# A change to a kernel

A Trainium2 kernel in raw Bass. Each change is traced through the code before it is run; then its result is given, and at the end why.

## The inputs

From the reference program:

~~~python
kernel_name = 'mk_flamingo_gated_d1_seqx_r4_2591c2'
~~~

The reference program's inputs, by name, type and shape:

~~~text
x: float32 [16, 256, 256]
ctx_1024: float32 [16, 256, 256]
g_xattn: float32 [1]
g_ffn: float32 [1]
L0_xattn_Wq: float32 [256, 256]
L0_xattn_bq: float32 [256]
L0_xattn_Wk: float32 [256, 256]
L0_xattn_bk: float32 [256]
L0_xattn_Wv: float32 [256, 256]
L0_xattn_bv: float32 [256]
L0_xattn_Wo: float32 [256, 256]
L0_xattn_bo: float32 [256]
L0_ffn_Wr: float32 [256, 8]
L0_ffn_br: float32 [8]
L0_ffn_W1: float32 [8, 256, 1024]
L0_ffn_b1: float32 [8, 1024]
L0_ffn_W2: float32 [8, 1024, 256]
L0_ffn_b2: float32 [8, 256]
~~~

## The kernel

This version passes the check below. Parts that the changes do not touch are left out, as marked.

~~~python
from contextlib import ExitStack
import concourse.bass as bass
from concourse import mybir
ALU = mybir.AluOpType
ACT = mybir.ActivationFunctionType
AX = mybir.AxisListType
F32 = mybir.dt.float32
F16 = mybir.dt.float16
BF16 = mybir.dt.bfloat16
I32 = mybir.dt.int32
ds = bass.ds
P = 128
EPS = 1e-5
WSCALE = 256.0
# ... lines 15 to 21 left out
def flamingo(nc, x, ctx_in, g_xattn, g_ffn, Wq, bq, Wk, bk, Wv, bv, Wo, bo, Wr, br, W1, b1, W2, b2, out):
    NB, L, D = x.shape
    E, _, H = W1.shape
    NH, DH = 16, D // 16
    C = L // P
    M = D // P
    HC = H // P
    T = NB * L
    NI = T // P
    SUB = 2
    TS = SUB * P
    NT = (2 * T + E * (TS - 1)) // TS
    NS = NT * SUB
    KR = NTERM * DH
    BIG = 3.0e38
    PAIR = 2 * C
    LISTED = E * T + 8 * TS
    EARLY_PAIRS = 5
    EARLY = -(-(EARLY_PAIRS * PAIR * P * 2 - E * (TS - 1)) // TS)
# ... lines 41 to 46 left out
    with ctx:
# ... lines 48 to 52 left out
        def sb(name, shape, dt, at=None):
            size = 1
            for s in shape[1:]:
                size *= s
            size *= 2 if dt in (F16, BF16) else 4
            size = -(-size // 32) * 32
            where = cursor if at is None else at
            t = nc.alloc_sbuf_tensor_at(name, shape, dt, offset=where[0])
            where[0] += size
            return t
        part_d = {s: [dram(f"{s}_parts{i}", (2, NTERM * P, L), F16) for i in range(2)] for s in "qk"}
        out_rows = out.rearrange("b t d -> (b t) d")
        xn2_d = dram("xn2_rows", (T + 1, D), F32)
# ... lines 66 to 73 left out
        slots = sb("slots", [P, NS, 2], F32)
# ... lines 75 to 115 left out
        gather_idx = [sb(f"gather_idx{i}", [P, SUB], I32) for i in range(2)]
        dest_f = [sb(f"dest_f{i}", [P, SUB], F32) for i in range(2)]
        dest_idx = [sb(f"dest_idx{i}", [P, SUB], I32) for i in range(2)]
        W_KEPT = 6
# ... lines 120 to 122 left out
        late_at = cursor[0]
        A = over
# ... lines 125 to 137 left out
        A[0] = late_at
        wo = sb("wo", [P, M, D], F32, A)
# ... lines 140 to 150 left out
        qs, ks, vaug, at = [], [], [], {}
# ... lines 152 to 165 left out
        cT = sb("cT", [P, M, L], F32, A)
        at["x2T"] = A[0]
        x2T = sb("x2T", [P, M, L], F32, A)
# ... lines 169 to 174 stand in the diff
        wst = [sb(f"wst{i}", [P, M * H // 2], F32, A) for i in range(2)]
        assert A[0] <= nc.sbuf_usable_end, (A[0], nc.sbuf_usable_end)
# ... lines 177 to 183 stand in the diff
        assert end <= at["qk", 1]
        (hh0, hl0), end = over_old(("qk", 1), *((f"{s}0", [P, HC, TS], F16) for s in ("hh", "hl")))
        assert end <= at["v", 1]
        yb, end = over_old(("v", 1), *((f"yb{i}", [P, SUB, D], F32) for i in range(2)))
        assert end <= at["probs"]
        (hh1, hl1), end = over_old("probs", *((f"{s}1", [P, HC, TS], F16) for s in ("hh", "hl")))
        assert end <= at["max"]
# ... lines 191 to 199 stand in the diff
        def bank(i):
            return banks[:, i, :]
        passed = sem("passed")
# ... lines 203 to 236 left out
        st_done, exp_done = sem("st_done"), sem("exp_done")
        av_mm, av_evac = sem("av_mm"), sem("av_evac")
# ... lines 239 to 241 left out
        x1_stored, xn2_stored = sem("x1_stored"), sem("xn2_stored")
        x2T_done, x2T_evac = sem("x2T_done"), sem("x2T_evac")
        lg_done, lg_evac = sem("lg_done"), sem("lg_evac")
        w_full = [sem(f"w_full{i}") for i in range(2)]
        w_hi, w_scaled = sem("w_hi"), sem("w_scaled")
        stage_free = [sem(f"stage_free{i}") for i in range(2)]
        dve_chain = sem("dve_chain")
        late_full = [sem(f"late_full{i}") for i in range(4)]
        late_hi, late_lo = sem("late_hi"), sem("late_lo")
# ... lines 251 to 253 left out
        picked_ready, rank_done, rank_evac = sem("picked_ready"), sem("rank_done"), sem("rank_evac")
        carry_ready, place_ready = sem("carry_ready"), sem("place_ready")
        tokens_ready, list_sent = sem("tokens_ready"), sem("list_sent")
        heads_full, passed_ready, absent_done = sem("heads_full"), sem("passed_ready"), sem("absent_done")
        counted, table_ready = sem("counted"), sem("table_ready")
        slots_full = [sem(f"slots_full{i}") for i in range(2)]
        idx_ready, dest_ready = sem("idx_ready"), sem("dest_ready")
        xg_full = [sem(f"xg_full{i}") for i in range(2)]
        gT_done, xh_ready, xl_ready = sem("gT_done"), sem("xh_ready"), sem("xl_ready")
        h_done, hid_ready, hh_ready, hl_ready = sem("h_done"), sem("hid_ready"), sem("hh_ready"), sem("hl_ready")
# ... lines 264 to 267 left out
        def hold(eng, s, v):
            eng.wait_ge(s, v)
            if not isinstance(v, int):
                eng.sem_inc(passed, 1)
        def wait(eng, s, v):
# ... lines 273 to 286 stand in the diff
        def parts_of(m):
            maxima = within(m, 0, NB - 1)
            ahead = within(m, 0, NB - 2)
            turns = within(m, 0, NB - 3)
            attention = within(m, 1, NB)
            post = within(m, 2, NB + 1)
# ... lines 293 to 296 left out
        def lists_at(m, par, first):
            return par == first % 2 and within(m, first, NB + 1)
# ... lines 299 to 301 left out
        def tiles(eng, step, extra, chain=None, per_step=0):
# ... lines 303 to 314 left out
        def there(j, ahead=0):
            return not isinstance(j, int) or 0 <= j + ahead < NT
# ... lines 317 to 325 stand in the diff
            if w == 0:
                return W1[e, half * P:(half + 1) * P, :]
            return W2[e, half * H // 2:(half + 1) * H // 2, :].rearrange("(c p) n -> p c n", p=P)
# ... lines 329 to 332 left out
        def _(sp):
            def load_x(n, t, par):
                wait(sp, xn_ready, 2 * (n - 1))
                sp.dma_start(xin[par][:], x_rows[n]).then_inc(xin_full[par], 16)
                wait(sp, ctxT_done, n - 1)
                sp.dma_start(cin[par][:], ctx_rows[n]).then_inc(cin_full[par], 16)
# ... lines 339 to 346 left out
            def load_part(n, par, name, h):
                stored, dst, full = (k_stored, ks, ks_full) if name == "k" else (q_stored, qs, qs_full)
                wait(sp, st_done, 8 * (n - 2) + 4 * (h + 1))
                hold(sp, stored, 16 * NTERM * (n + 1))
                for m in range(2):
                    a = HALF_ROWS * m
                    sp.dma_start(dst[par][a:a + KR, 4 * h:4 * h + 4, :],
                                 part_d[name][par][m].rearrange("(r h) t -> r h t", h=8)[:, 4 * h:4 * h + 4, :]).then_inc(full[h], 16)
            def max_row(n, par, s):
                hold(sp, nm_evac, 2 * n + s + 1)
# ... lines 357 to 365 stand in the diff
                wait(sp, x1_ready, 2 * n)
                sp.dma_start(xres[:], x_rows[n]).then_inc(xres_full, 16)
# ... lines 368 to 371 left out
            sp.dma_start(oT[E * HC:E * HC + M, 0, 0:P], bv.rearrange("(m p) -> m p", p=P)).then_inc(bias_rows, 16)
            sp.dma_start(oT[0:E * HC, 0, 0:P], b1.rearrange("e (c p) -> (e c) p", p=P)).then_inc(bias_rows, 16)
            for dst, w in ((cn, Wk), (x1b, Wq), (wv, Wv)):
                sp.dma_start(dst[:], w.rearrange("(m p) n -> p m n", p=P)).then_inc(qkv_full, 16)
            for dst, w in ((wo, Wo), (wr, Wr)):
                sp.dma_start(dst[:], w.rearrange("(m p) n -> p m n", p=P)).then_inc(consts, 16)
# ... lines 378 to 383 stand in the diff
            sp.wait_ge(row_const_ready, 1)
            for i in range(2):
# ... lines 386 to 388 left out
            for name in "kq":
                store_part(0, 0, name)
                for h in range(2):
# ... lines 392 to 403 stand in the diff
                base = sp.value_load(tile_base[0:1, j:j + 1], min_val=0, max_val=LISTED - TS)
                sp.dma_start(slots[:, j * SUB:(j + 1) * SUB, :],
                             list_d[ds(base, TS), :].rearrange("(s p) v -> p s v", p=P)).then_inc(slots_full[j % 2], 16)
# ... lines 407 to 429 stand in the diff
                    load_part(m + 1, 1 - par, "k", 0)
                if maxima:
# ... lines 432 to 439 stand in the diff
                        wait(sp, stage_free[w], 2 * (t - 1) + par + 1)
                        if w == 0:
                            src = W1[ds(e, 1), par * P:(par + 1) * P, :].rearrange("e p n -> p (e n)")
                        else:
# ... lines 444 to 463 stand in the diff
            for j in range(EARLY, NT):
                slot_load(j)
# ... lines 466 to 468 left out
        def _(pool):
            for i in range(2):
                pool.sem_inc(stage_free[i], 1)
# ... lines 472 to 498 left out
            def norm2(n):
                inverse_root(n, 1)
                wait(pool, xn2_stored, 16 * n)
                wait(pool, x2T_done, n)
                normalize(n, x1b, xn2b, 1, xn2_ready)
            def residual(n):
                hold(pool, xres_full, 16 * (n + 1))
                if isinstance(n, int) and n == 0:
                    hold(pool, obias_ready, 1)
                nc.gpsimd.tensor_tensor(xres[:], xres[:], out_bias[:].unsqueeze(1).broadcast_to([P, C, D]),
                                        ALU.add).then_inc(xb_ready, 1)
# ... lines 510 to 527 left out
            def tokens(q):
                wait(pool, list_sent, 16 * 2 * PAIR * q)
                for kk in range(2):
                    ins = nc.gpsimd.tensor_copy(entry[:, kk, :, 0], tok4[:])
                ins.then_inc(tokens_ready, 1)
                hold(pool, tokens_ready, 2 * q + 1)
                nc.gpsimd.tensor_scalar(tok4[:], tok4[:], float(PAIR * P), None, ALU.add).then_inc(tokens_ready, 1)
            def enlist(q, kk):
                if kk == 0:
                    hold(pool, place_ready, q + 1)
                    hold(pool, gate_ready, q + 1)
                    hold(pool, tokens_ready, 2 * q + 2)
# ... lines 540 to 545 stand in the diff
                if post:
                    residual(m - 2)
                listing = lists_at(m, par, LEAD + 1)
                if listing:
                    tokens(t - 2)
                if turns:
# ... lines 552 to 571 stand in the diff
                    hold(pool, dest_ready, j + 1)
                    if isinstance(j, int) and j == 0:
                        hold(pool, x1_stored, 16 * NB)
                    wait(pool, y_sent[1 - par], 16 * SUB * (lap + par))
                else:
# ... lines 577 to 594 stand in the diff
                if there(j, -2):
# ... lines 596 to 603 stand in the diff
        @block.scalar
        def _(act):
# ... lines 606 to 611 left out
            nc.scalar.activation(bias_col[:].rearrange("p i m -> p (i m)"), banks[:, 7, E * HC:E * HC + 3 * M], ACT.Copy).then_inc(biases_ready, 1)
            nc.scalar.activation(b1_col[:], banks[:, 7, 0:E * HC], ACT.Copy, scale=HSCALE).then_inc(biases_ready, 1)
            act.wait_ge(biases_ready, 2)
            act.wait_ge(pool_ready, 1)
            nc.scalar.activation(qk_col[:].rearrange("p i m -> p (i m)"), bias_col[:, 1:3, :].rearrange("p i m -> p (i m)"),
                                 ACT.Copy, scale=QSCALE).then_inc(biases_ready, 1)
# ... lines 618 to 620 left out
            def norm_T(n):
                act.wait_ge(xT_done, n + 1)
                wait(act, q_done, n)
                nc.scalar.activation(xnT[:].rearrange("p m t -> p (m t)"), bank(4), ACT.Copy).then_inc(xT_evac, 1)
            def context_T(n, par):
                act.wait_ge(ctxT_done, n + 1)
                wait(act, v_done, n - 1)
                nc.scalar.activation(ctxT[par][:].rearrange("p m t -> p (m t)"), bank(5), ACT.Copy).then_inc(ctxT_evac, 1)
# ... lines 629 to 639 left out
            def values(n, par):
                act.wait_ge(v_done, n + 1)
                wait(act, av_mm, 8 * (n - 1))
# ... lines 643 to 645 left out
            def max_row(n, s):
                act.wait_ge(nm_done, 2 * n + s + 1)
                wait(act, row_full[s], 32 * n)
                nc.scalar.activation(negmax_row[s][:], banks[0:8, 6 - (1 - s), 0:L], ACT.Copy, scale=1.0 / ROWC).then_inc(nm_evac, 1)
            def attended_T(n):
                act.wait_ge(cT_done, n + 1)
                wait(act, o_done, n)
                nc.scalar.activation(cT[:].rearrange("p m t -> p (m t)"), bank(5), ACT.Copy).then_inc(cT_evac, 1)
            def norm2_T(n):
                act.wait_ge(x2T_done, n + 1)
                wait(act, lg_done, n)
                nc.scalar.activation(x2T[:].rearrange("p m t -> p (m t)"), bank(6), ACT.Copy).then_inc(x2T_evac, 1)
            def late_high(i):
                e, w, half = LATE[i]
                act.wait_ge(late_full[stage_no[i]], 16 * stage_lap[i])
# ... lines 661 to 667 left out
                elif i == 4:
                    act.wait_ge(q_done, NB)
# ... lines 670 to 675 stand in the diff
            act.wait_ge(biases_ready, 3)
            context_T(0, 0)
# ... lines 678 to 680 left out
            context_T(1, 1)
            norm_T(1)
# ... lines 683 to 689 stand in the diff
                    nc.scalar.activation(weight_at(e, w, 0, half * HALF, (half + 1) * HALF), wst[w][:], ACT.Copy,
                                         scale=WSCALE).then_inc(w_hi, 1)
                def exp(v):
                    n = m - 1
                    act.wait_ge(st_done, 8 * n + v + 1)
                    wait(act, av_mm, 8 * n + v - 1)
                    nc.scalar.activation(probs[v % 2][:].rearrange("p h t -> p (h t)"),
                                         banks[:, 2:4, :].rearrange("p b t -> p (b t)"),
                                         ACT.Exp, scale=float(DH) ** -0.5 / QSCALE / QSCALE).then_inc(exp_done, 1)
                def copy_out(g):
                    n = m - 1
                    act.wait_ge(av_mm, 8 * n + 2 * g + 2)
                    if g == 0:
                        wait(act, tok_done, 2 * n)
                    nc.scalar.activation(oT[:, g, :], banks[:, 7, 0:L], ACT.Copy).then_inc(av_evac, 1)
                for v in range(8):
# ... lines 706 to 731 left out
                    elif v == 6:
                        if turns:
# ... lines 734 to 739 stand in the diff
                        late_high(late_at_step[v])
                if attention:
                    copy_out(3)
# ... lines 743 to 761 stand in the diff
                                               ACT.Relu, bias=b1_col[:, ds(e * HC + c, 1)], scale=HSCALE / WSCALE / WSCALE)
                ins.then_inc(hid_ready, 1)
            def step(j, t, i):
# ... lines 765 to 774 left out
                    norm2_T(NB - 1)
                elif isinstance(j, int) and j == 2:
# ... lines 777 to 790 stand in the diff
        def _(dve):
            chain = [0, 0]
            def link(ins):
                chain[0] += 1
                ins.then_inc(dve_chain, 1)
                dve.wait_ge(dve_chain, chain[0] + chain[1])
# ... lines 797 to 799 left out
            def settle():
                dve.wait_ge(dve_chain, chain[0] + chain[1])
# ... lines 802 to 825 left out
            def attended(n, c):
                dve.wait_ge(tok_done, 2 * n + c + 1)
                rows = bank(5 + c).rearrange("p (h w) -> p h w", w=32)
# ... lines 829 to 831 left out
                nc.vector.tensor_tensor(cn[:, c, :].rearrange("p (h d) -> p h d", d=DH), rows[:, :, 0:DH],
                                        recip[c][:].unsqueeze(2).broadcast_to([P, NH, DH]), ALU.mult).then_inc(cn_ready, 1)
            def residual(n):
                dve.wait_ge(o_done, n + 1)
                dve.wait_ge(xb_ready, n + 1)
                wait(dve, x1_stored, 16 * n)
                for c in range(C):
                    nc.vector.scalar_tensor_tensor(out=x1b[:, c, :], in0=banks[:, 6, c * D:(c + 1) * D], scalar=tanh_x[:],
                                                   in1=xres[:, c, :], op0=ALU.mult, op1=ALU.add).then_inc(x1_ready, 1)
# ... lines 841 to 844 left out
            def router(n, par, at_bank=5):
                dve.wait_ge(lg_done, n + 1)
                nc.vector.tensor_tensor(logits[:, par * C:(par + 1) * C, :], banks[:, at_bank, 0:C * E].rearrange("p (c e) -> p c e", e=E),
                                        br_b[:].unsqueeze(1).broadcast_to([P, C, E]), ALU.add).then_inc(lg_evac, 1)
# ... lines 849 to 922 left out
            def carry_on(q):
                settle()
                dve.wait_ge(rank_done, q + 1)
                nc.vector.tensor_tensor(carry[:], carry[:], csum[:], ALU.add).then_inc(carry_ready, 1)
            def places(q):
                dve.wait_ge(rank_done, q + 1)
                if isinstance(q, int) and q == EARLY_PAIRS or isinstance(q, int) and q == NB // 2 - 1:
                    nc.vector.tensor_copy(e_cnt[:], banks[:, 5, PAIR * E:(PAIR + 1) * E]).then_inc(counted, 1)
                nc.vector.tensor_tensor(place_e[:], banks[:, 5, 0:PAIR * E].rearrange("p (i e) -> p i e", e=E),
                                        region_e[:].unsqueeze(1).broadcast_to([P, PAIR, E]), ALU.add).then_inc(rank_evac, 1)
            def choose_place(q):
                dve.wait_ge(rank_evac, q + 1)
                mark(nc.vector.tensor_tensor(chosen[:], onehot[:], place_e[:].unsqueeze(1).broadcast_to([P, 2, PAIR, E]), ALU.mult))
            def sum_place():
                settle()
                mark(nc.vector.tensor_reduce(place_f[:], chosen[:], AX.X, ALU.add))
            def whole_place(q):
                settle()
                wait(dve, list_sent, 16 * 2 * PAIR * q)
                nc.vector.tensor_copy(place_i[:], place_f[:]).then_inc(place_ready, 1)
            def gate_sum(q):
                dve.wait_ge(gexp_ready, q + 1)
                mark(nc.vector.tensor_scalar(share[:], gexp[:], 1.0, None, ALU.add))
            def gate_share():
                settle()
                mark(nc.vector.reciprocal(share[:], share[:]))
            def gate_first(q):
                settle()
                wait(dve, list_sent, 16 * 2 * PAIR * q)
                mark(nc.vector.tensor_scalar(entry[:, 0, :, 1], share[:], tanh_f[:], None, ALU.mult))
            def gate_second():
                settle()
                nc.vector.tensor_tensor(entry[:, 1, :, 1], entry[:, 0, :, 1], gexp[:], ALU.mult).then_inc(gate_ready, 1)
# ... lines 956 to 961 left out
            def tile_table(first, n):
# ... lines 963 to 968 left out
                nc.vector.tensor_copy(tile_expert[:, first:first + n], te_sum[0:1, 0:n]).then_inc(table_ready, 1)
            def early_table():
# ... lines 971 to 973 left out
                nc.vector.scalar_tensor_tensor(out=tile_base[:, 0:EARLY], in0=tile_no[0:1, 0:EARLY], scalar=float(TS), in1=tb_sum[0:1, 0:EARLY],
                                               op0=ALU.mult, op1=ALU.add).then_inc(table_ready, 1)
# ... lines 976 to 978 left out
            def later_table():
# ... lines 980 to 987 left out
                nc.vector.scalar_tensor_tensor(out=tile_base[:, EARLY:NT], in0=tile_no[0:1, 0:LATER], scalar=float(TS), in1=tb_sum[0:1, :],
                                               op0=ALU.mult, op1=ALU.add).then_inc(table_ready, 1)
# ... lines 990 to 998 left out
                link(nc.vector.tensor_tensor(filler[:], filler[:], many[:], ALU.mult))
                link(nc.vector.scalar_tensor_tensor(out=filler[:], in0=filler[:], scalar=-float(T), in1=absent[:], op0=ALU.add, op1=ALU.add))
# ... lines 1001 to 1007 stand in the diff
                        places(q)
                    if w == 1 and ahead:
# ... lines 1010 to 1069 left out
                            pick(q)
                    elif w == 6:
                        if splits:
# ... lines 1073 to 1092 stand in the diff
                nc.vector.scalar_tensor_tensor(out=xl[par][:].rearrange("p m t -> p (m t)"), in0=bank(4 + par), scalar=WSCALE,
                                               in1=xh[par][:].rearrange("p m t -> p (m t)"), op0=ALU.mult,
                                               op1=ALU.subtract).then_inc(xl_ready, 1)
            def cut_hidden(j, par, half):
                dve.wait_ge(hid_ready, 4 * j + 2 * (half + 1))
                if half == 0:
                    wait(dve, y_done, SUB * (j - 1))
# ... lines 1100 to 1103 left out
            def listed_top(q):
                top_value(q, 0)
                top_equal(q, 0)
                top_numbers()
                top_first()
                top_onehot(0)
                hide_top(q)
                top_value(q, 1)
                top_equal(q, 1)
                top_numbers()
                top_first()
                top_onehot(1)
# ... lines 1116 to 1139 stand in the diff
                dve.wait_ge(y_done, SUB * j + s + 1)
                if s == 0:
                    wait(dve, y_sent[par], 16 * SUB * lap)
                    dve.wait_ge(slots_full[par], 16 * (lap + 1))
# ... lines 1144 to 1146 left out
                link(nc.vector.scalar_tensor_tensor(out=yb[par][:, s, :], in0=banks[:, 6 + s, 0:D], scalar=1.0 / HSCALE / WSCALE,
                                                    in1=b2_b[:, ds(e, 1), :].rearrange("p e d -> p (e d)"), op0=ALU.mult, op1=ALU.add))
                link(nc.vector.scalar_tensor_tensor(out=yb[par][:, s, :], in0=banks[:, 6 + s, D:2 * D], scalar=1.0 / HSCALE / WSCALE,
# ... lines 1150 to 1156 stand in the diff
                    e = dve.value_load(tile_expert[0:1, ds(j - 1, 1)], min_val=0, max_val=E - 1)
# ... lines 1158 to 1183 stand in the diff
        @block.tensor
        def _(pe):
            pe.wait_ge(pool_ready, 1)
# ... lines 1187 to 1258 left out
            def scores(n, par, v_):
# ... lines 1260 to 1267 left out
                ins.then_inc(st_done, 1)
            def attend(n, par, v_):
# ... lines 1270 to 1276 left out
                    ins = nc.tensor.matmul(banks[32 * j:32 * j + 32, 7, 0:L], vaug[par][:, c, 8 * (j // 2) + 2 * g + j % 2, :],
                                           probs[v_ % 2][:, j, :], start=(c == 0), stop=(c == C - 1))
                ins.then_inc(av_mm, 1)
            def turn_out(n, c):
                if c == 0:
                    pe.wait_ge(av_evac, 4 * (n + 1))
                    wait(pe, lg_evac, n)
                else:
                    pe.wait_ge(nm_evac, 2 * NB if isinstance(n, int) and n == NB - 1 else 2 * (n + 2))
                for g in range(4):
                    ins = nc.tensor.transpose(bank(5 + c).rearrange("p (m g x) -> p m g x", m=2, g=4)[:, :, g, :],
                                              oT[:, g, c * P:(c + 1) * P], ident[:])
                ins.then_inc(tok_done, 1)
# ... lines 1290 to 1303 left out
            def router(n, rank_of=None, at=5):
                pe.wait_ge(x2T_evac, n + 1)
                if within(n, 0, NB - 5):
                    pe.wait_ge(ctxT_evac, n + 5)
                if rank_of is not None:
                    pe.wait_ge(rank_evac, rank_of + 1)
                for c in range(C):
                    for m in range(M):
                        ins = nc.tensor.matmul(banks[:, at, c * E:(c + 1) * E], x2T[:, m, c * P:(c + 1) * P], wr[:, m, :],
                                               start=(m == 0), stop=(m == M - 1))
                ins.then_inc(lg_done, 1)
            def ranks(q):
# ... lines 1316 to 1331 left out
            def gathered_T(j, lap, par):
                pe.wait_ge(xg_full[par], 16 * SUB * (lap + 1))
                wait(pe, xl_ready, j - 1)
# ... lines 1335 to 1337 left out
                ins.then_inc(gT_done, 1)
            def first(j, par, e, c):
                if c == 0:
                    pe.wait_ge(xl_ready, j + 1)
                if c % 2 == 0:
                    wait(pe, hid_ready, 4 * (j - 1) + c // 2 + 1)
                dst = banks[:, c // 2, c % 2 * TS:(c % 2 + 1) * TS]
                for m in range(M):
                    a = m * H + c * P
                    hi, lo = weight_at(e, 0, 0, a, a + P), weight_at(e, 0, 1, a, a + P)
                    nc.tensor.matmul(dst, hi, xh[par][:, m, :], start=(m == 0), stop=False)
                    nc.tensor.matmul(dst, hi, xl[par][:, m, :], start=False, stop=False)
                    ins = nc.tensor.matmul(dst, lo, xh[par][:, m, :], start=False, stop=(m == M - 1))
                if c % 2 == 1:
                    ins.then_inc(h_done, 1)
            def second(j, par, e, s, c):
                if c == 0:
                    pe.wait_ge(hl_ready, 2 * (j + 1))
                    wait(pe, y_ready, SUB * (j - 1) + s + 1)
# ... lines 1357 to 1377 left out
            def body(t, par):
                m = 2 * t + par
                maxima, ahead, turns, attention, post, weights, splits, judged = parts_of(m)
                for u in range(8):
# ... lines 1382 to 1420 left out
                        attend(m - 1, 1 - par, u)
                    if u == 6 and isinstance(m, int) and m == NB:
# ... lines 1423 to 1429 stand in the diff
                            pe.wait_ge(nm_evac, 2 * m + 1)
# ... lines 1431 to 1451 stand in the diff
                    e1 = pe.value_load(tile_expert[0:1, ds(j + 1, 1)], min_val=0, max_val=E - 1)
                if there(j, -1):
                    e2 = pe.value_load(tile_expert[0:1, ds(j - 1, 1)], min_val=0, max_val=E - 1)
# ... lines 1455 to 1463 stand in the diff
                    if there(j, -1):
                        for k in range(SUB):
# ... lines 1466 to 1473 stand in the diff
                    router(NB - 1, None, 7)
                elif isinstance(j, int) and j == TILE_LEAD - 1:
                    pe.wait_ge(table_ready, 4)
                    pe.wait_ge(xl_ready, TILE_LEAD + 2)
# ... lines 1478 to 1498 left out
~~~

## The check

Each version is built for the chip and then run in the instruction-level simulator with its race detector on. The run must end, and the outputs must be finite and agree with the reference within bounds. A version can fail by a data race, a semaphore race, a deadlock, NaN or inf, wrong values, a read of memory that it has not written, or a refusal by the build. The simulator fills memory that was never written with NaN and refuses most reads of bytes that still belong to an earlier tile.

## Change 1, to the kernel above

~~~diff
--- before.py
+++ after.py
@@ -169,6 +169,8 @@
         xres = sb("xres", [P, C, D], F32, A)
         x1b = sb("x1b", [P, C, D], F32, A)
         xn2b = sb("xn2b", [P, C, D], F32, A)
+        at["raw"] = A[0]
+        raw = [sb(f"raw{i}", [P, M * H // 2], F32, A) for i in range(2)]
         wst_at = (nc.sbuf_usable_end - 2 * (M * H // 2) * 4) // 64 * 64
         assert A[0] <= wst_at, (A[0], wst_at)
         A[0] = wst_at
@@ -177,7 +179,6 @@
         def over_old(name, *tensors):
             here = [at[name]]
             return [sb(n, shape, dt, here) for n, shape, dt in tensors], here[0]
-        raw, _ = over_old(("qk", 0), *((f"raw{i}", [P, M * H // 2], F32) for i in range(2)))
         hid, end = over_old(("qk", 0), *((f"hid{i}", [P, HC // 2, TS], F32) for i in range(2)))
         assert end <= at["v", 0]
         xg, end = over_old(("v", 0), *((f"xg{i}", [P, SUB, D], F32) for i in range(2)))
@@ -191,9 +192,9 @@
         hh, hl = [hh0, hh1], [hl0, hl1]
         (b2_b,), end = over_old("max", ("b2_b", [P, E, D], F32))
         assert end <= at["x2T"]
-        at["wst"], at["wo"] = wst_at, late_at
-        (xh0, xl0, xh1, xl1), end = over_old("wst", *((f"{s}{i}", [P, M, TS], F16) for i in range(2) for s in ("xh", "xl")))
-        assert end <= wst_at + M * H // 2 * 4
+        at["wo"] = late_at
+        (xh0, xl0, xh1, xl1), end = over_old("raw", *((f"{s}{i}", [P, M, TS], F16) for i in range(2) for s in ("xh", "xl")))
+        assert end <= at["raw"] + M * H // 2 * 4
         xh, xl = [xh0, xh1], [xl0, xl1]
         (passed_by,), end = over_old("wo", ("passed_by", [P, E, P], BF16))
         banks = ctx.enter_context(nc.psum_tensor("banks", [P, 8, 512], F32))
@@ -273,14 +274,14 @@
             if isinstance(v, int) and v <= 0:
                 return
             hold(eng, s, v) if eng.engine in HOLDS else eng.wait_ge(s, v)
-        LEAD, TILE_LEAD = 4, 6
+        LEAD, TILE_LEAD = 4, 8
         def bodies(eng, body):
             for m in range(LEAD):
                 body(m // 2, m % 2)
-            with eng.Fori(LEAD // 2, NB // 2 - 1) as t:
+            with eng.Fori(LEAD // 2, NB // 2 - 2) as t:
                 body(t, 0)
                 body(t, 1)
-            for m in range(NB - 2, NB + 1):
+            for m in range(NB - 4, NB + 1):
                 body(m // 2, m % 2)
         def within(m, first, last):
             return not isinstance(m, int) or first <= m <= last
@@ -317,9 +318,9 @@
         def weight_at(e, w, part, a, b):
             return wall[:, ds(e, 1), w, part, a:b].rearrange("p e n -> p (e n)")
         LATE = [(e, w, half) for w in range(2) for e in range(W_KEPT, E) for half in range(2)]
-        stage = [wst[0], wst[1], wst[0], wst[1], wst[0], wst[1], raw[0], raw[1]]
-        stage_no = [0, 1, 0, 1, 0, 1, 2, 3]
-        stage_lap = [1, 1, 2, 2, 3, 3, 1, 1]
+        stage = [raw[0], raw[1], wst[0], wst[1]] * 2
+        stage_no = [0, 1, 2, 3] * 2
+        stage_lap = [1] * 4 + [2] * 4
         assert len(LATE) == len(stage)
         HALF = M * H // 2
         def weight_rows(e, w, half):
@@ -357,9 +358,10 @@
                 for m in range(2):
                     a = HALF_ROWS * m + KR
                     sp.dma_start(qs[par][a:a + 1, 4 * s:4 * s + 4, :], negmax_row[s][4 * m:4 * m + 4, :]).then_inc(row_full[s], 16)
-            def results(n):
+            def result_rows(n):
                 hold(sp, x1_ready, 2 * (n + 1))
                 sp.dma_start(out_rows[ds(n * L, L), :].rearrange("(c p) d -> p c d", p=P), x1b[:]).then_inc(x1_stored, 16)
+            def norm_rows(n):
                 hold(sp, xn2_ready, 2 * (n + 1))
                 sp.dma_start(xn2_d[ds(n * L, L), :].rearrange("(c p) d -> p c d", p=P), xn2b[:]).then_inc(xn2_stored, 16)
             def residual(n):
@@ -378,6 +380,7 @@
             sp.dma_start(bo_b[:], bo.partition_broadcast(P)).then_inc(consts, 16)
             sp.dma_start(br_b[:], br.partition_broadcast(P)).then_inc(consts, 16)
             load_x(1, 0, 1)
+            load_x(2, 1, 0)
             sp.dma_start(xn2_d[T:T + 1, :], x[0, 0:1, :]).then_inc(idle_listed, 16)
             sp.wait_ge(idle_ready, 1)
             sp.dma_start(list_d.rearrange("(p k) v -> p (k v)", p=P), probs[1][:].rearrange("p h t -> p (h t)")[:, 0:2 * IDLE_AT]).then_inc(idle_listed, 16)
@@ -392,12 +395,10 @@
                     load_part(0, 0, name, h)
             def late_load(i):
                 e, w, half = LATE[i]
-                if i < 2:
-                    hold(sp, stage_free[i], 2 * W_KEPT + 1)
-                elif i < 6:
-                    hold(sp, late_lo, i - 1)
-                else:
-                    hold(sp, st_done, 8 * (NB - 1))
+                if i in (2, 3):
+                    hold(sp, stage_free[i - 2], 2 * W_KEPT + 1)
+                elif i >= 4:
+                    hold(sp, late_lo, i - 3)
                 sp.dma_start(stage_view(stage[i], w), weight_rows(e, w, half)).then_inc(late_full[stage_no[i]], 16)
             def slot_load(j):
                 wait(sp, slots_full[j % 2], 16 * (j // 2))
@@ -407,23 +408,14 @@
             def body(t, par):
                 m = 2 * t + par
                 maxima, ahead, turns, attention, post, weights, splits, judged = parts_of(m)
-                if turns:
-                    load_x(m + 2, t + 1, par)
-                if maxima and within(m, 1, NB):
-                    load_part(m, par, "k", 1)
-                    load_part(m, par, "q", 1)
                 if attention:
                     max_row(m - 1, 1 - par, 1)
-                if post:
-                    residual(m - 2)
+                if isinstance(m, int) and m == NB - 2:
+                    late_load(0)
+                    late_load(1)
                 if isinstance(m, int) and m == NB - 1:
-                    late_load(2)
-                    late_load(3)
-                if isinstance(m, int) and m == NB:
-                    hold(sp, table_ready, 2)
-                    hold(sp, list_sent, 16 * 2 * PAIR * EARLY_PAIRS)
-                    for j in range(4):
-                        slot_load(j)
+                    late_load(4)
+                    late_load(5)
                 if ahead:
                     store_part(m + 1, 1 - par, "k")
                     store_part(m + 1, 1 - par, "q")
@@ -432,8 +424,27 @@
                     max_row(m, par, 0)
                 if ahead:
                     load_part(m + 1, 1 - par, "q", 0)
+                if within(m, 0, NB - 4):
+                    load_x(m + 3, t, 1 - par)
+                if isinstance(m, int) and m == NB - 1:
+                    hold(sp, table_ready, 2)
+                    hold(sp, list_sent, 16 * 2 * PAIR * EARLY_PAIRS)
+                    for j in range(2):
+                        slot_load(j)
+                    late_load(6)
+                    late_load(7)
                 if post:
-                    results(m - 2)
+                    result_rows(m - 2)
+                if within(m, 1, NB):
+                    residual(m - 1)
+                if ahead:
+                    load_part(m + 1, 1 - par, "k", 1)
+                    load_part(m + 1, 1 - par, "q", 1)
+                if isinstance(m, int) and m == NB:
+                    for j in range(2, 6):
+                        slot_load(j)
+                if post:
+                    norm_rows(m - 2)
                 if weights:
                     for w in range(2):
                         e = t - 1
@@ -444,20 +455,15 @@
                             src = W2[ds(e, 1), par * H // 2:(par + 1) * H // 2, :].rearrange("e (c p) n -> p (e c) n", p=P)
                         sp.dma_start(stage_view(wst[w], w), src).then_inc(w_full[w], 16)
                 if isinstance(m, int) and m == NB - 2:
-                    late_load(0)
-                    late_load(1)
-                if isinstance(m, int) and m == NB - 1:
-                    late_load(4)
-                    late_load(5)
-                    late_load(6)
-                    late_load(7)
+                    late_load(2)
+                    late_load(3)
             bodies(sp, body)
-            residual(NB - 1)
-            for j in range(4, EARLY):
+            for j in range(6, EARLY):
                 slot_load(j)
             hold(sp, o_done, NB)
             sp.dma_start(b2_b[:].rearrange("p e d -> p (e d)"), b2.rearrange("e d -> (e d)").partition_broadcast(P)).then_inc(b2_full, 16)
-            results(NB - 1)
+            result_rows(NB - 1)
+            norm_rows(NB - 1)
             hold(sp, list_sent, 16 * 2 * NI)
             sp.dma_start(heads[:], list_d[0:E * T, :].rearrange("(e t) v -> t e v", e=E)[0:P]).then_inc(heads_full, 16)
             hold(sp, table_ready, 4)
@@ -540,6 +546,16 @@
                 for i in range(PAIR):
                     nc.gpsimd.indirect_dma_start(list_d, bass.IndirectOffsetOnAxis(place_i[:, kk, i:i + 1], 0),
                                                  entry[:, kk, i, :], None).then_inc(list_sent, 16)
+            def gather(j, lap, par):
+                hold(pool, slots_full[par], 16 * (lap + 1))
+                wait(pool, xg_full[par], 16 * SUB * lap)
+                nc.gpsimd.tensor_copy(gather_idx[par][:].unsqueeze(2), slots[:, ds(j * SUB, SUB), 0:1]).then_inc(idx_ready, 1)
+                hold(pool, idx_ready, j + 1)
+                wait(pool, gT_done, j - 1)
+                rows = xn2_d[0:EARLY_PAIRS * 2 * L, :] if isinstance(j, int) and j < EARLY else xn2_d
+                for s in range(SUB):
+                    nc.gpsimd.indirect_dma_start(xg[par][:, s, :], None, rows,
+                                                 bass.IndirectOffsetOnAxis(gather_idx[par][:, s:s + 1], 0)).then_inc(xg_full[par], 16)
             def body(t, par):
                 m = 2 * t + par
                 maxima, ahead, turns, attention, post, weights, splits, judged = parts_of(m)
@@ -552,20 +568,15 @@
                     norm1(m + 2, par)
                 if post:
                     norm2(m - 2)
+                if isinstance(m, int) and m == NB - 1:
+                    hold(pool, av_mm, 8 * (NB - 1))
+                    hold(pool, xn2_stored, 16 * EARLY_PAIRS * 2)
+                    gather(0, 0, 0)
+                    gather(1, 0, 1)
                 if listing:
                     enlist(t - 2, 0)
                     enlist(t - 2, 1)
             bodies(pool, body)
-            def gather(j, lap, par):
-                hold(pool, slots_full[par], 16 * (lap + 1))
-                wait(pool, xg_full[par], 16 * SUB * lap)
-                nc.gpsimd.tensor_copy(gather_idx[par][:].unsqueeze(2), slots[:, ds(j * SUB, SUB), 0:1]).then_inc(idx_ready, 1)
-                hold(pool, idx_ready, j + 1)
-                wait(pool, gT_done, j - 1)
-                rows = xn2_d[0:EARLY_PAIRS * 2 * L, :] if isinstance(j, int) and j < EARLY else xn2_d
-                for s in range(SUB):
-                    nc.gpsimd.indirect_dma_start(xg[par][:, s, :], None, rows,
-                                                 bass.IndirectOffsetOnAxis(gather_idx[par][:, s:s + 1], 0)).then_inc(xg_full[par], 16)
             def scatter(j, par, s, lap):
                 hold(pool, y_ready, SUB * j + s + 1)
                 if s == 0:
@@ -577,18 +588,11 @@
                     hold(pool, y_sent[par], 16 * (SUB * lap + 1))
                 nc.gpsimd.indirect_dma_start(out_rows, bass.IndirectOffsetOnAxis(dest_idx[par][:, s:s + 1], 0),
                                              yb[par][:, s, :], None, compute_op=ALU.add).then_inc(y_sent[par], 16)
-            hold(pool, av_mm, 8 * (NB - 1))
-            hold(pool, xn2_stored, 16 * EARLY_PAIRS * 2)
-            gather(0, 0, 0)
-            gather(1, 0, 1)
             residual(NB - 1)
-            tokens(NB // 2 - 2)
             gather(2, 1, 0)
             norm2(NB - 1)
             gather(3, 1, 1)
-            enlist(NB // 2 - 2, 0)
-            enlist(NB // 2 - 2, 1)
-            tokens(NB // 2 - 1)
+            tokens(NB // 2 - 2)
             def step(j, t, i):
                 if there(j, 2) and not (isinstance(j, int) and j < 2):
                     gather(j + 2, t + 1, i)
@@ -596,8 +600,12 @@
                     scatter(j - 2, i, 1, t - 1)
                 if there(j, -1):
                     scatter(j - 1, 1 - i, 0, t + (i - 1) // 2)
-                if isinstance(j, int) and j in (3, 4):
-                    enlist(NB // 2 - 1, j - 3)
+                if isinstance(j, int) and j in (2, 3):
+                    enlist(NB // 2 - 2, j - 2)
+                if isinstance(j, int) and j == 3:
+                    tokens(NB // 2 - 1)
+                if isinstance(j, int) and j in (4, 5):
+                    enlist(NB // 2 - 1, j - 4)
                 if isinstance(j, int) and j == TILE_LEAD - 1:
                     hold(pool, xn2_stored, 16 * NB)
             tiles(pool, step, 2)
@@ -670,6 +678,13 @@
                     act.wait_ge(v_done, NB)
                 nc.scalar.activation(wall[:, e, w, 0, half * HALF:(half + 1) * HALF], stage[i][:], ACT.Copy,
                                      scale=WSCALE).then_inc(late_hi, 1)
+            def high_x(j, par):
+                act.wait_ge(gT_done, j + 1)
+                if isinstance(j, int) and j == 0:
+                    act.wait_ge(late_lo, 5)
+                wait(act, h_done, 4 * (j - 1))
+                nc.scalar.activation(xh[par][:].rearrange("p m t -> p (m t)"), bank(4 + par), ACT.Copy,
+                                     scale=WSCALE).then_inc(xh_ready, 1)
             def spread(q):
                 act.wait_ge(diff_ready, q + 1)
                 nc.scalar.activation(gexp[:], diff[:], ACT.Exp).then_inc(gexp_ready, 1)
@@ -683,7 +698,7 @@
             def body(t, par):
                 m = 2 * t + par
                 maxima, ahead, turns, attention, post, weights, splits, judged = parts_of(m)
-                late_at_step = {NB - 1: {0: 0, 1: 1, 6: 2, 7: 3}, NB: {2: 4, 3: 5, 4: 6, 5: 7}}.get(m, {}) if isinstance(m, int) else {}
+                late_at_step = {NB - 1: {0: 0, 1: 1, 3: 2, 4: 3, 6: 4, 7: 5}, NB: {0: 6, 1: 7}}.get(m, {}) if isinstance(m, int) else {}
                 def high(w):
                     e, half = split_at(t, par)
                     act.wait_ge(w_full[w], 16 * (2 * e + half + 1))
@@ -734,6 +749,8 @@
                             context_T(m + 2, par)
                             norm_T(m + 2)
                     elif v == 7:
+                        if isinstance(m, int) and m == NB:
+                            high_x(0, 0)
                         if post:
                             norm2_T(m - 2)
                     if v in late_at_step:
@@ -743,19 +760,10 @@
                 if lists_at(m, par, LEAD):
                     spread(t - 2)
             bodies(act, body)
-            def high_x(j, par):
-                act.wait_ge(gT_done, j + 1)
-                if isinstance(j, int) and j == 0:
-                    act.wait_ge(late_lo, 6)
-                wait(act, h_done, 4 * (j - 1))
-                nc.scalar.activation(xh[par][:].rearrange("p m t -> p (m t)"), bank(4 + par), ACT.Copy,
-                                     scale=WSCALE).then_inc(xh_ready, 1)
             def relu(j, e, b):
                 half = b // 2
                 if b % 2 == 0:
                     wait(act, hl_ready, 2 * (j - 1) + half + 1)
-                if isinstance(j, int) and j == 0 and b == 0:
-                    act.wait_ge(late_lo, len(LATE))
                 act.wait_ge(h_done, 4 * j + b + 1)
                 for c in (2 * b, 2 * b + 1):
                     ins = nc.scalar.activation(hid[half][:, c % (HC // 2), :], banks[:, b, c % 2 * TS:(c % 2 + 1) * TS],
@@ -777,14 +785,12 @@
                     spread(NB // 2 - 1)
                 elif isinstance(j, int) and j == TILE_LEAD - 1:
                     act.wait_ge(table_ready, 4)
-            high_x(0, 0)
             act.wait_ge(table_ready, 2)
             e = act.value_load(tile_expert[0:1, 0:1], min_val=0, max_val=E - 1)
             relu(0, e, 0)
-            relu(0, e, 1)
             attended_T(NB - 1)
-            relu(0, e, 2)
-            relu(0, e, 3)
+            for b in range(1, 4):
+                relu(0, e, b)
             high_x(1, 1)
             tiles(act, step, 0)
         @block.vector
@@ -1001,7 +1007,7 @@
             def body(t, par):
                 m = 2 * t + par
                 maxima, ahead, turns, attention, post, weights, splits, judged = parts_of(m)
-                late_at_step = {NB - 1: {1: 0, 2: 1, 7: 2}, NB: {0: 3, 3: 4, 4: 5, 5: 6, 6: 7}}.get(m, {}) if isinstance(m, int) else {}
+                late_at_step = {NB - 1: {1: 0, 2: 1, 4: 2, 5: 3, 7: 4}, NB: {0: 5, 1: 6, 2: 7}}.get(m, {}) if isinstance(m, int) else {}
                 listing, gating, q = lists_at(m, par, LEAD), lists_at(m, par, LEAD + 1), t - 2
                 for w in range(8):
                     if gating and w == 0:
@@ -1073,20 +1079,20 @@
                             low(1, t, par)
                     if w in late_at_step:
                         late_low(late_at_step[w])
-                    if isinstance(m, int) and m == NB - 1 and w == 6:
+                    if isinstance(m, int) and m == NB - 1 and w == 3:
                         early_table()
             PER_LAP = 2 * (1 + 1 + 2) + (5 + 1 + 5 + 1 + 1 + 1) + 3
             dve.wait_ge(iota_ready, 1)
             for m in range(LEAD):
                 body(m // 2, m % 2)
-            with dve.Fori(LEAD // 2, NB // 2 - 1) as t:
+            with dve.Fori(LEAD // 2, NB // 2 - 2) as t:
                 chain[1] = (t - LEAD // 2) * PER_LAP
                 was = chain[0]
                 body(t, 0)
                 body(t, 1)
                 assert chain[0] == was + PER_LAP, (chain, was)
-            chain[0], chain[1] = was + (NB // 2 - 1 - LEAD // 2) * PER_LAP, 0
-            for m in range(NB - 2, NB + 1):
+            chain[0], chain[1] = was + (NB // 2 - 2 - LEAD // 2) * PER_LAP, 0
+            for m in range(NB - 4, NB + 1):
                 body(m // 2, m % 2)
             def low_x(j, par):
                 dve.wait_ge(xh_ready, j + 1)
@@ -1116,24 +1122,23 @@
                 spacing(q)
                 pick(q)
             low_x(0, 0)
-            n, q = NB - 1, NB // 2 - 2
-            places(q)
-            router(n - 1, 0)
+            n = NB - 1
             attended(n, 0)
             attended(n, 1)
-            choose_place(q)
+            router(n - 1, 0, 7)
             cut_hidden(0, 0, 0)
-            sum_place()
             residual(n)
             norm2_stats(n)
-            whole_place(q)
-            gate_sum(q)
-            gate_share()
-            gate_first(q)
-            gate_second()
-            carry_on(q)
             cut_hidden(0, 0, 1)
             low_x(1, 1)
+            def entries(q):
+                choose_place(q)
+                sum_place()
+                whole_place(q)
+                gate_sum(q)
+                gate_share()
+                gate_first(q)
+                gate_second()
             def result(j, lap, par, s, e):
                 if isinstance(j, int) and j == 0 and s == 0:
                     dve.wait_ge(b2_full, 16)
@@ -1150,7 +1155,6 @@
                                                     in1=yb[par][:, s, :], op0=ALU.mult, op1=ALU.add))
                 nc.vector.tensor_scalar(yb[par][:, s, :], yb[par][:, s, :], slots[:, ds(j * SUB + s, 1), 1:2].rearrange("p a b -> p (a b)"), None,
                                         ALU.mult).then_inc(y_ready, 1)
-            q = NB // 2 - 1
             def step(j, t, i):
                 fixed = isinstance(j, int)
                 if there(j, -1):
@@ -1158,26 +1162,21 @@
                     result(j - 1, t + (i - 1) // 2, 1 - i, 0, e)
                 if there(j, 2):
                     low_x(j + 2, i)
-                if fixed and j == 2:
-                    places(q)
-                    choose_place(q)
-                    sum_place()
-                    whole_place(q)
-                    gate_sum(q)
+                if fixed and j in (0, 2):
+                    places(NB // 2 - 2 + j // 2)
                 if there(j, -1):
                     result(j - 1, t + (i - 1) // 2, 1 - i, 1, e)
-                if fixed and j == 2:
-                    gate_share()
-                    gate_first(q)
-                    gate_second()
-                if fixed and j == 3:
+                if fixed and j in (1, 3):
+                    entries(NB // 2 - 2 + j // 2)
+                if fixed and j == 4:
                     later_table()
                 if there(j, 1):
                     for half in range(2):
                         cut_hidden(j + 1, 1 - i, half)
                 if fixed and j == 0:
                     router(NB - 1, 1, 7)
-                    listed_top(q)
+                    carry_on(NB // 2 - 2)
+                    listed_top(NB // 2 - 1)
                 elif fixed and j == TILE_LEAD - 1:
                     fillers()
             tiles(dve, step, 1, chain, 2 * SUB + 1)
@@ -1423,7 +1422,7 @@
                         gathered_T(0, 0, 0)
                     if u == 7 and post:
                         norm2_T(m - 2)
-                    if u == 7 and lists_at(m, par, LEAD):
+                    if u == 7 and lists_at(m, par, LEAD) and within(m, 0, NB - 1):
                         if turns:
                             pe.wait_ge(ctxT_evac, m + 3)
                         elif maxima:
@@ -1431,21 +1430,21 @@
                         ranks(t - 2)
             bodies(pe, body)
             n = NB - 1
-            router(n - 1, NB // 2 - 2)
+            turn_out(n, 0)
+            turn_out(n, 1)
+            router(n - 1, None, 7)
             pe.wait_ge(table_ready, 2)
             pe.wait_ge(late_lo, len(LATE))
             e = pe.value_load(tile_expert[0:1, 0:1], min_val=0, max_val=E - 1)
             first(0, 0, e, 0)
             first(0, 0, e, 1)
-            turn_out(n, 0)
-            turn_out(n, 1)
-            for c in range(2, 6):
-                first(0, 0, e, c)
             attended_T(n)
-            first(0, 0, e, 6)
-            first(0, 0, e, 7)
+            first(0, 0, e, 2)
+            first(0, 0, e, 3)
             output(n, 0)
             output(n, 1)
+            for c in range(4, HC):
+                first(0, 0, e, c)
             gathered_T(1, 0, 1)
             def step(j, t, i):
                 if there(j, 1):
@@ -1455,9 +1454,9 @@
                 if isinstance(j, int) and j == 1:
                     pe.wait_ge(x2T_evac, NB)
                     pe.wait_ge(lg_evac, NB)
-                elif isinstance(j, int) and j == 2:
-                    pe.wait_ge(xl_ready, 4)
-                    ranks(NB // 2 - 1)
+                if isinstance(j, int) and j in (0, 2):
+                    pe.wait_ge(xl_ready, j + 2)
+                    ranks(NB // 2 - 2 + j // 2)
                 for c in range(HC):
                     if there(j, 1):
                         first(j + 1, 1 - i, e1, c)
@@ -1466,8 +1465,8 @@
                             n = SUB * c + k
                             second(j - 1, 1 - i, e2, n // HC, n % HC)
                     if there(j, 2) and c == HC // 2:
-                        if isinstance(j, int) and j == 3:
-                            pe.wait_ge(rank_evac, NB // 2)
+                        if isinstance(j, int) and j in (1, 3):
+                            pe.wait_ge(rank_evac, NB // 2 - 1 + j // 2)
                         gathered_T(j + 2, t + 1, i)
                 if isinstance(j, int) and j == 0:
                     norm2_T(NB - 1)
~~~

### Trace

1. Hunks in order.
 - `raw0/1` get their own bytes before `wst_at`; `xh/xl` move from `wst` onto `raw`.
 - `TILE_LEAD` goes 6 to 8. The runtime loop ends at `NB // 2 - 2`, and static bodies run from `NB - 4`.
 - `stage`, `stage_no` and `stage_lap` are reordered over four stages.
 - SP: `results` is split into `result_rows` and `norm_rows`; `load_x` runs one block further ahead; late loads, slot loads and residual loads move earlier.
 - Pool: `gather(0)` and `gather(1)` move into body NB-1; `enlist` and `tokens` for pair NB/2-2 move into the steps.
 - ACT: `high_x(0, 0)` moves into body NB; late highs are re-timed; the `late_lo` wait leaves `relu`; `attended_T` follows `relu(0, e, 0)`.
 - DVE: late lows and `early_table` are re-timed; the tail is reordered; `entries` is new; `carry_on` moves into step 0.
 - PE: body NB loses `ranks`; the tail begins with both `turn_out` calls, then `router(n - 1, None, 7)`; `ranks` moves to steps 0 and 2.

2. Sizes. Bank 6 holds `c * D:(c + 1) * D` for C columns, and `turn_out` fixes M = 2, so D = 256. `h_done` rises by 4 a tile, so HC = 8 and H = 1024. A `raw` tensor is 2·1024/2·4 = 4096 B. Each `xh`/`xl` is 2·256·2 = 1024 B, and four make 4096 B, so the assertion `end <= at["raw"] + M * H // 2 * 4` holds with equality. The region grows by 8 KiB; the cursor's total is in lines left out.

3. Does `xh0` overwrite a stage still being read? `raw0` serves late pieces 0 and 4. `high_x` at j = 0 waits `late_lo` 5, so low parts 0 to 4 are done, and each follows its high part. Piece 5 uses `raw1`, beyond the four tensors. Nothing is overwritten too soon.

4. Late loads. Pieces 0 and 1 load with no wait into bytes that are now dedicated. Pieces 2 and 3 hold `stage_free[i - 2]` at 13. Pieces 4 to 7 hold `late_lo` 1 to 4, the piece four earlier on the same stage. `stage_lap` gives 16, then 32. In body NB-1 SP holds `late_lo` 1 and 2 (DVE w = 1, 2), then `table_ready` 2 (w = 3), then 3 and 4 (w = 4, 5). The printed SP work after those holds serves later stages, so no cycle shows here.

5. `load_x(m + 3, t, 1 - par)` waits `xn_ready` 2(m + 2), which covers block m + 1, the earlier user of that parity of `xin`. The last trip is m = NB-4, loading block NB-1. Body 12 is static when NB = 16. These waits match the buffers.

6. `xres`: the SP call is now `residual(m - 1)` in body m, with `wait(sp, x1_ready, 2 * n)` for n = m - 1. That is reached by DVE `residual(m - 2)` in body m, so the old contents have been read. Body NB loads block NB-1, which replaces the removed tail call.

7. `gather(0)` in body NB-1: `xg` lies over `vaug[0]`, whose last reader is `attend(NB - 2)`. `hold(pool, av_mm, 8 * (NB - 1))` covers it. The slot loads for tiles 0 and 1 are issued in SP's same body. The hold on `xn2_stored` covers the ten early blocks that `rows` names. These close.

8. PE tail, first instruction: what does `turn_out(n, 0)` wait for, with n = NB-1? The unchanged function reads `pe.wait_ge(av_evac, 4 * (n + 1))` and then `wait(pe, lg_evac, n)`. The value NB-1 is positive, so `wait` does not return early.
 - The only printed increment of `lg_evac` is in DVE's `router`, `.then_inc(lg_evac, 1)`, once per block. A count of NB-1 means the routers of blocks 0 to NB-2 have been evacuated.
 - The router of block NB-2 is the tail's own: PE `router(n - 1, None, 7)` and DVE `router(n - 1, 0, 7)`. DVE's waits `lg_done` NB-1.
 - PE now issues `turn_out(n, 0)`, `turn_out(n, 1)`, then that router. The wait precedes the matmuls whose evacuation must satisfy it.

9. Could the body already have supplied that count? PE's router for block NB-2 waits `x2T_evac` NB-1, which comes from ACT's `norm2_T(m - 2)` at v = 7 of body NB, the very end of the bodies. Both engines then call that router in the tail, and block NB-1's router follows in step 0. The `lg_done, n + 1` numbering makes the tail call number NB-1. Before it `lg_evac` is NB-2. For NB = 16 the wait asks for 15 and the count stands at 14.

10. Could DVE run ahead and supply it? DVE's new tail is `low_x(0, 0)`, `attended(n, 0)`, `attended(n, 1)`, then `router(n - 1, 0, 7)`. `attended(n, 0)` waits `tok_done` 2n + 1, which `turn_out(n, 0)` has not raised. Even without that, `dve.wait_ge(lg_done, n + 1)` inside the router needs PE's later matmuls. The old tail issued `router(n - 1, NB // 2 - 2)` before `turn_out`, and DVE's router before `attended`, so the same wait could be met. The new order closes a cycle: PE waits for DVE's router, DVE waits for PE's `turn_out`. The Trainium skill's TensorE page says that engine pulls only weight loads ahead, while its matmuls start in program order; that offers no way past this wait.

11. Later places. In DVE step 0, `places(NB // 2 - 2)` runs, then `carry_on` and `listed_top(NB // 2 - 1)`, whose `top_onehot(0)` and `top_onehot(1)` take no pair number. Step 1 then calls `entries(NB // 2 - 2)`, where `choose_place` multiplies `onehot[:]` by `place_e`. Unless the left-out body of `top_onehot` writes elsewhere, pair NB/2-2 would be placed by the next pair's choice and the list would be wrong. The bank 5 hand-over itself reads sound: `ranks` waits `xl_ready` 2 and 4, and `gathered_T(3)` and `gathered_T(5)` wait `rank_evac` 7 and 8 for NB = 16.

12. Weighing. The `onehot` order is a probable wrong value, but it lies beyond the PE tail. The wait for `lg_evac` NB-1 ahead of `router(NB - 2)` comes earlier and fails on every schedule, because each engine takes its own stream in order. The space total and the start-up lines cannot be checked from the print. The forecast is that the run stops with PE at `turn_out(NB - 1, 0)` and DVE at `attended(NB - 1, 0)`, each waiting on the other.

Verdict before the run: it deadlocks (chance of passing: 3 in 100).

### Result

The version deadlocked.

~~~text
DeadlockException: Deadlock detected!
simulate(): machine quiescent with 40 timeline(s) still parked — deadlock:
  core 0 I-12888: parked on SemWait { wait: SyncWait { sync_type: semaphore, id: 211, ant_name: Some("h_done"), wait_mode: sem_ge_imm, wait_value: Some(1), wait_reg: None }, receive_overhead_ns: 4 }
  core 0 I-1798: parked on SemWait { wait: SyncWait { sync_type: semaphore, id: 122, ant_name: Some("var_ready1"), wait_mode: sem_ge_imm, wait_value: Some(16), wait_reg: None }, receive_overhead_ns: 35 }
  core 0 I-5015: parked on SemWait { wait: SyncWait { sync_type: semaphore, id: 156, ant_name: Some("tok_done"), wait_mode: sem_ge_imm, wait_value: Some(31), wait_reg: None }, receive_overhead_ns: 7 }
  core 0 I-8009: parked on SemWait { wait: SyncWait { sync_type: semaphore, id: 169, ant_name: Some("lg_evac"), wait_mode: sem_ge_imm, wait_value: Some(15), wait_reg: None }, receive_overhead_ns: 29 }
[cut]
~~~

## Trying a fix

Steps 8 to 10: PE parks on `lg_evac` 15, DVE on `tok_done` 31, in the cut message. Bank 5 last held router NB-3, so the tail `turn_out` needs only NB-2. Step 11: `entries(NB // 2 - 2)` must precede `listed_top`, which likely overwrites `onehot`.

~~~diff
--- before.py
+++ after.py
@@ -1167,6 +1167,6 @@
                 if there(j, -1):
                     result(j - 1, t + (i - 1) // 2, 1 - i, 1, e)
-                if fixed and j in (1, 3):
-                    entries(NB // 2 - 2 + j // 2)
+                if fixed and j == 3:
+                    entries(NB // 2 - 1)
                 if fixed and j == 4:
                     later_table()
@@ -1175,4 +1175,5 @@
                         cut_hidden(j + 1, 1 - i, half)
                 if fixed and j == 0:
+                    entries(NB // 2 - 2)
                     router(NB - 1, 1, 7)
                     carry_on(NB // 2 - 2)
@@ -1280,5 +1281,5 @@
                 if c == 0:
                     pe.wait_ge(av_evac, 4 * (n + 1))
-                    wait(pe, lg_evac, n)
+                    wait(pe, lg_evac, n - 1 if isinstance(n, int) and n == NB - 1 else n)
                 else:
                     pe.wait_ge(nm_evac, 2 * NB if isinstance(n, int) and n == NB - 1 else 2 * (n + 2))
~~~

PE passes `turn_out` at `lg_evac` 14, and `tok_done` 31 releases DVE. Banks 6 and 7 are free by `av_evac` 4 * NB, since ACT's `copy_out(3)` follows its `norm2_T(NB - 2)`. The earlier `entries` needs only `rank_evac` 7, the exponentials of body NB and the lists of pair 5. The risk is an unprinted wait in `ranks`, or a reader of `gexp` or another shared buffer in the re-timed steps, which the deadlock hid. Chance of passing: 72 in 100.

The patched version passed the check.

The run confirms that the deadlock is gone; the patched version was not run on a chip. The `lg_evac` hunk cures it and keeps both `turn_out` calls first. "Bank 5 last held router NB-3" is true among routers only: `turn_out(NB - 2, 0)` wrote it later. The waits that cover that later use stand partly in left-out lines; the check found no race there. The `entries` hunks guess at left-out lines, were not tested alone, and give up step 1's place for that pair.

## Why change 1 failed

The rule: a wait may count only increments that can happen without anything its own engine issues after the wait. Before the change PE's `router(n - 1, NB // 2 - 2)` preceded `turn_out`, and DVE's router preceded `attended`. The change reversed both orders and left `turn_out` counting the evacuation of router NB-2, which PE now issues after that wait. The rule comes from the code's waits. A chip would hang too: the TensorE page says that only LDWEIGHTS is pulled ahead while matmuls keep program order, and the vector queue is strict FIFO.

The trace in hindsight. Steps 8 to 10 decided it, and the message bears out their arithmetic.

Step 1 is wrong about one call: `tokens(NB // 2 - 2)` stays in Pool's tail, after `gather(3, 1, 1)`. The calls that move into the steps are both `enlist` calls for that pair and `tokens(NB // 2 - 1)`. The verdict does not rest on it.

Step 2 gives a false reason: "`turn_out` fixes M = 2". The `m=2` there splits a bank's 512 columns; M = 2 follows from `W1[e, half * P:(half + 1) * P, :]`, whose two halves make D = 256.

Steps 6 and 9 leaned on left-out body calls; the parked `lg_evac` wait supports step 9.

Step 11's second fault stays likely, since no run showed it: `listed_top(NB // 2 - 1)` before `entries(NB // 2 - 2)`. The patched version does not have that order, since it calls `entries(NB // 2 - 2)` in step 0 ahead of `listed_top`.

The space doubt of step 12 is settled: the version built and ran to the deadlock.

To carry over. When work is moved behind other work on the same engine, re-derive every semaphore count that the work now ahead of it waits for. A count that includes an increment which depends on the moved work closes a cycle.
